# A change to a kernel

A Trainium2 kernel in Tile. Each change is traced through the code before it is run; then its result is given, and at the end why.

## The inputs

From the reference program:

~~~python
kernel_name = 'mk_adaln_ffn_d2_seqx_r8_82e8f0'
~~~

The reference program's inputs, by name, type and shape:

~~~text
x: float32 [8, 128, 512]
itok_B_0_7: int32 [8]
itok_B_3_7: int32 [8]
L0_cond_W: float32 [512, 512]
L0_cond_Wr: float32 [8, 512]
L0_cond_A: float32 [8, 16, 512]
L0_cond_B: float32 [8, 512, 16]
L0_ffn_qweight_gu: uint32 [64, 2752]
L0_ffn_qzeros_gu: uint32 [4, 344]
L0_ffn_scales_gu: float32 [4, 2752]
L0_ffn_g_idx_gu: int32 [512]
L0_ffn_qweight_down: uint32 [172, 512]
L0_ffn_qzeros_down: uint32 [10, 64]
L0_ffn_scales_down: float32 [10, 512]
L0_ffn_g_idx_down: int32 [1376]
L1_cond_weight: float32 [8, 512, 512]
L1_ffn_ln_w: float32 [512]
L1_ffn_gate_w: float32 [1792, 512]
L1_ffn_up_w: float32 [1792, 512]
L1_ffn_down_w: float32 [512, 1792]
~~~

## The kernel

This version passes the check below.

~~~python
from contextlib import ExitStack
import numpy as np
import concourse.bacc as bacc
import concourse.bass as bass
import concourse.tile as tile
from concourse import mybir
from concourse._compat import with_exitstack
from concourse.bass_utils import run_bass_kernel_spmd
from concourse.engine_type import EngineType
from concourse.masks import make_identity
F32 = mybir.dt.float32
F32R = mybir.dt.float32r
I32 = mybir.dt.int32
U32 = mybir.dt.uint32
U16 = mybir.dt.uint16
BF16 = mybir.dt.bfloat16
AF = mybir.ActivationFunctionType
ALU = mybir.AluOpType
P = 128
B, T, D = 8, 128, 512
NT = B * T
TB = 512
NTB = NT // TB
NWARM = 13
KC = D // P
E, R = 8, 16
LANG_BIAS = 5.0
SCALING = 2.0
RMS_EPS = 1e-5
INTER0 = 1376
NW = INTER0 // 8
NJ0 = 11
CH0 = [P] * 10 + [INTER0 - 10 * P]
NG_GU = 4
NG_D = 10
BLOCKS0 = [(0, 4), (4, 8), (8, 11)]
INTER1 = 1792
NJ1 = INTER1 // P
BLOCKS1 = [(0, 4), (4, 8), (8, 11), (11, 14)]
EPS = 2.0**-12
HSCALE = 1.0 - 2.0**-13
DSCALE = -EPS / (1.0 + EPS)
HLSCALE = -(1.0 + EPS) / EPS
FAR = 2.0**12
LEAST, MOST = 2.0**-60, 2.0**60
NGOOD = KC + NJ0 + 3 * (2 * NJ0 + KC)
def network(tc: tile.TileContext, a, out, by_groups, flag=None):
    with ExitStack() as ctx:
        network_in(ctx, tc, a, out, by_groups, flag)
def network_in(ctx, tc, a, out, by_groups, flag):
    nc = tc.nc
    const = ctx.enter_context(tc.tile_pool(name="const", bufs=1, side="left"))
    psum = ctx.enter_context(tc.tile_pool(name="psum", bufs=4, space=bass.MemoryType.PSUM))
    def pair(name):
        return psum.tile([P, 2, 512], F32, tag="ps", name=name)
    def bank(name):
        return pair(name)[:, 0, :]
    def banks_of(name, n):
        some = [pair(name) for _ in range(n // 2)]
        return [x[:, i, :] for x in some for i in range(2)]
    xT = const.tile([P, KC, NT], F32, name="xT")
    a3 = [const.tile([P, KC, NT], F32R, name=f"a{i}") for i in range(2)]
    cond_stack, h_stack, w1_stack, ad_stack = (ExitStack() for _ in range(4))
    cp = cond_stack.enter_context(tc.tile_pool(name="cond", bufs=1, side="right"))
    def behind(inst, other):
        info = mybir.DependencyInfo(mybir.DependencyClass.NoSync, mybir.DependencyReason.SCHED_ONLY)
        tc.add_manual_dep(inst.ins, other.ins.name, info, reason="order")
    queues = {"act": [], "dve": []}
    load = {"act": 0.0, "dve": 0.0}
    clock = [0.0]
    def charge(engine, us):
        load[engine] = max(load[engine], clock[0] - 0.3) + us
    def took(engine, n):
        return 0.1 + n / 1000 if engine == "act" else 0.15 + n / 950
    def queue(engine, name, us, fn, place=None, at=0.0):
        q = queues[engine]
        q.insert(len(q) if place is None else place, (name, us, at, fn))
    def run(engine, i):
        name, us, _, fn = queues[engine].pop(i)
        charge(engine, us)
        fn()
    def pump(slack=0.4):
        for engine, q in queues.items():
            while load[engine] < clock[0] + slack:
                now = max(load[engine], clock[0])
                ready = [i for i, task in enumerate(q) if task[2] <= now]
                if not ready:
                    break
                run(engine, ready[0])
    def flush(name):
        for engine in ("act", "dve", "act", "dve"):
            while any(task[0] == name for task in queues[engine]):
                run(engine, 0)
    def spent(n):
        clock[0] += 0.2326 * n
        pump(-0.6)
    def rescale(ps, by):
        n = ps.free_size()
        engine = min(load, key=lambda e: max(load[e], clock[0]) + took(e, n))
        charge(engine, took(engine, n))
        if engine == "act":
            nc.scalar.activation(ps, ps, AF.Copy, scale=by)
        else:
            nc.vector.tensor_scalar(ps, ps, by, None, ALU.mult)
    def queue_split(name, x, parts):
        n = x.free_size()
        hi, lo = parts[:2]
        def low():
            nc.vector.tensor_tensor(lo, x, hi.bitcast(F32), ALU.subtract)
            if len(parts) == 3:
                queue("dve", name, took("dve", n), diff, place=0)
        def diff():
            nc.vector.scalar_tensor_tensor(
                parts[2], lo.bitcast(F32), -1.0 / EPS, hi.bitcast(F32), ALU.mult, ALU.add
            )
        def high():
            nc.scalar.activation(hi, x, AF.Copy, scale=HSCALE)
            queue("dve", name, took("dve", n), low, place=0, at=load["act"] + 0.3)
        queue("act", name, took("act", n), high, place=0, at=clock[0] + 0.6)
    xsrc = a["xT"].rearrange("(c p) t -> p c t", p=P)
    wa = cp.tile([P, KC, E + E * R], F32, name="wa")
    wT = cp.tile([P, KC, D], F32, name="wT")
    bT = cp.tile([P, D], F32, name="bT")
    g_idx = const.tile([P, KC + NJ0], I32, name="g_idx")
    ids = const.tile([P, 2, B], I32, name="ids")
    shifts = const.tile([P, 2], U16, name="shifts")
    def load_x(c, tb):
        cols = slice(tb * TB, (tb + 1) * TB)
        (nc.sync, nc.scalar)[c % 2].dma_start(out=xT[:, c, cols], in_=xsrc[:, c, cols])
    nc.sync.dma_start(out=wa, in_=a["WA"])
    for c in (1, 0, 3, 2):
        load_x(c, 0)
    for half, eng in enumerate((nc.sync, nc.scalar)):
        cs = slice(2 * half, 2 * half + 2)
        eng.dma_start(out=wT[:, cs, :], in_=a["WT"][:, cs, :])
    nc.sync.dma_start(out=ids[:, 0, :], in_=a["ids0"].partition_broadcast(P))
    for c in (1, 0, 3, 2):
        load_x(c, 1)
    nc.scalar.dma_start(out=bT, in_=a["BT"])
    nc.sync.dma_start(out=shifts, in_=a["shifts"])
    nc.sync.dma_start(out=g_idx[:, :KC], in_=a["g_idx_gu"])
    nc.sync.dma_start(out=g_idx[:, KC:], in_=a["g_idx_d"])
    nc.sync.dma_start(out=ids[:, 1, :], in_=a["ids1"].partition_broadcast(P))
    ones = cp.tile([P, TB], BF16, name="ones")
    nc.vector.memset(ones, 1.0)
    idle = bank("idle")
    for _ in range(NWARM):
        nc.tensor.matmul(idle, lhsT=ones[:, :P], rhs=ones, start=True, stop=True)
    iota_p = const.tile([P, 1], I32, name="iota_p")
    nc.gpsimd.iota(iota_p, pattern=[[0, 1]], base=0, channel_multiplier=1)
    iota_e = const.tile([P, E], I32, name="iota_e")
    nc.gpsimd.iota(iota_e, pattern=[[1, E]], base=0, channel_multiplier=0)
    ident = const.tile([P, P], F32, name="ident")
    make_identity(nc, ident)
    eps = const.tile([P, 1], F32, name="eps")
    nc.gpsimd.memset(eps, RMS_EPS)
    ln_w = const.tile([P, KC], F32, name="ln_w")
    def in_range(dst, src, n, name):
        wrap = const.tile(list(src.shape), F32, name=f"wrap_{name}")
        nc.vector.tensor_scalar(wrap, src, 0.0, float(n), ALU.is_lt, ALU.mult)
        nc.vector.tensor_tensor(wrap, wrap, src, ALU.add)
        nc.vector.tensor_scalar(dst, wrap, 0.0, float(n - 1), ALU.max, ALU.min)
    idx = const.tile([P, KC + NJ0], I32, name="idx")
    row1 = const.tile([P, B], I32, name="row1")
    def indices():
        in_range(idx[:, :KC], g_idx[:, :KC], NG_GU, "gu")
        in_range(idx[:, KC:], g_idx[:, KC:], NG_D, "d")
        lora = const.tile([P, B], F32, name="lora")
        in_range(lora, ids[:, 1, :], E, "l1")
        nc.vector.scalar_tensor_tensor(
            row1, lora, float(P), iota_p.to_broadcast([P, B]), ALU.mult, ALU.add
        )
    def gather(dst, table, at):
        return nc.gpsimd.indirect_dma_start(
            out=dst,
            out_offset=None,
            in_=table,
            in_offset=bass.IndirectOffsetOnAxis(ap=at, axis=0),
        )
    ebc = iota_e[:, None, :].to_broadcast([P, TB // T, E])
    def experts(tb):
        got = []
        for i, ps in enumerate(banks_of("experts", TB // T // 2)):
            ps = ps[:, : 2 * (E + E * R)].rearrange("p (b n) -> p b n", b=2)
            for k in range(2):
                b = tb * (TB // T) + 2 * i + k
                for c in range(KC):
                    nc.tensor.matmul(
                        ps[:, k, :],
                        lhsT=xT[:, c, b * T : (b + 1) * T],
                        rhs=wa[:, c, :],
                        start=(c == 0),
                        stop=(c == KC - 1),
                    )
            got.append(ps)
        return got
    def gated(tb, banks):
        nb = TB // T
        ct = lambda shape, name, dt=F32: cp.tile(shape, dt, tag=name, bufs=2, name=name)
        logits = ct([P, nb, E], "logits")
        tok = ids[:, 0, tb * nb : (tb + 1) * nb, None]
        nc.vector.tensor_tensor(logits, tok.to_broadcast([P, nb, E]), ebc, ALU.is_equal)
        for i, ps in enumerate(banks):
            some = logits[:, 2 * i : 2 * i + 2, :]
            nc.vector.scalar_tensor_tensor(some, some, LANG_BIAS, ps[:, :, :E], ALU.mult, ALU.add)
        top = ct([P, nb, 8], "top")
        topi = ct([P, nb, 8], "topi", U32)
        for b in range(nb):
            nc.vector.max(top[:, b, :], logits[:, b, :])
            nc.vector.max_index(topi[:, b, :], top[:, b, :], logits[:, b, :])
        w = ct([P, 2, nb, 1], "w")
        dif = ct([P, nb, 1], "dif")
        ex = ct([P, nb, 1], "ex")
        nc.vector.tensor_tensor(dif, top[:, :, 1:2], top[:, :, 0:1], ALU.subtract)
        nc.scalar.activation(ex, dif, AF.Exp)
        nc.vector.tensor_scalar(dif, ex, 1.0, None, ALU.add)
        nc.vector.reciprocal(dif, dif)
        nc.vector.tensor_scalar(w[:, 0], dif, SCALING, None, ALU.mult)
        nc.vector.tensor_tensor(w[:, 1], w[:, 0], ex, ALU.mult)
        gates = ct([P, nb, E], "gates")
        second = ct([P, nb, E], "second")
        for n, g in enumerate((gates, second)):
            nc.vector.tensor_tensor(g, topi[:, :, n : n + 1].to_broadcast([P, nb, E]), ebc, ALU.is_equal)
            nc.vector.tensor_tensor(g, g, w[:, n].to_broadcast([P, nb, E]), ALU.mult)
        nc.vector.tensor_tensor(gates, gates, second, ALU.add)
        hg = ct([P, nb, E * R], "hg")
        for i, ps in enumerate(banks):
            some = slice(2 * i, 2 * i + 2)
            nc.vector.tensor_tensor(
                hg[:, some, :].rearrange("p b (e r) -> p b e r", e=E),
                ps[:, :, E:].rearrange("p b (e r) -> p b e r", e=E),
                gates[:, some, :, None].to_broadcast([P, 2, E, R]),
                ALU.mult,
            )
        return hg
    def base_of(tb):
        got = banks_of("base", KC)
        for m in range(KC):
            for c in range(KC):
                nc.tensor.matmul(
                    got[m],
                    lhsT=wT[:, c, m * P : (m + 1) * P],
                    rhs=xT[:, c, tb * TB : (tb + 1) * TB],
                    start=(c == 0),
                    stop=False,
                )
        return got
    def low_rank(base, hg):
        pg = bank("hgT")
        for i in range(TB // T):
            nc.tensor.transpose(pg[:, i * T : (i + 1) * T], hg[:, i, :], ident)
        hgT = cp.tile([P, TB], F32, tag="hgT", bufs=2, name="hgT_sb")
        nc.scalar.copy(hgT, pg)
        for m in range(KC):
            nc.tensor.matmul(
                base[m], lhsT=bT[:, m * P : (m + 1) * P], rhs=hgT, start=False, stop=True
            )
    def nibble(dst, src, s):
        nc.vector.tensor_scalar(dst, src, 4 * s, 15, ALU.logical_shift_right, ALU.bitwise_and)
    def own_nibble(dst, src, k):
        nc.vector.tensor_scalar(
            dst, src, shifts[: dst.shape[0], k // 10 : k // 10 + 1], 15,
            ALU.logical_shift_right, ALU.bitwise_and,
        )
    def zeros_gu(zq, qz, s, j0, j1):
        w = CH0[j0] // 8
        dst = zq.rearrange("p a j (s i) -> p a j s i", s=8)[:, :, :, s, :]
        src = qz[:, s // 4, :, 16 * j0 : 16 * j0 + (j1 - j0) * w]
        nibble(dst, src.rearrange("p a (j i) -> p a j i", i=w), s % 4)
    def zeros_d(zq, qz, r):
        nibble(zq[:, :, r * P : (r + 1) * P], qz, r)
    def differences(dst, wq, zq):
        nc.vector.scalar_tensor_tensor(dst, wq, 1.0, zq, ALU.subtract, ALU.subtract)
    def quantised(dst, wq, zq, n):
        differences(
            dst.rearrange("p c (h n) -> p (c h) n", n=n), wq.rearrange("p c (h n) -> p (c h) n", n=n), zq
        )
    def by_groups_of_scales():
        gu_stack = ExitStack()
        gup = gu_stack.enter_context(tc.tile_pool(name="gup", bufs=1, side="left"))
        sc = const.tile([P, 2 * NJ0, NG_GU], F32, name="sc")
        scd = const.tile([P, KC, NG_D], F32, name="scd")
        qz = gup.tile([P, 2, 2 * KC, NW], U16, name="qz")
        qws, qwds, wqs, dqs, zqs, wds, h2 = {}, {}, {}, {}, {}, {}, {}
        def load_qw(j0, j1):
            n0, n1 = 2 * P * j0, 2 * P * j0 + 2 * sum(CH0[j0:j1])
            t = gup.tile([P, KC, 4 * P], U16, tag="qw", bufs=2, name="qw")
            nc.sync.dma_start(out=t[:, :, : n1 - n0], in_=a["qw_gu"][:, :, n0:n1])
            for j in range(j0, j1):
                at = 2 * P * (j - j0)
                qws[j] = t[:, :, at : at + 2 * CH0[j]]
        pairs0 = [(j, min(j + 2, NJ0)) for j in range(0, NJ0, 2)]
        load_qw(*pairs0[0])
        nc.sync.dma_start(
            out=qz.rearrange("p h a w -> p (h a w)"), in_=a["qzb_gu"].partition_broadcast(P)
        )
        load_qw(*pairs0[1])
        nc.sync.dma_start(out=sc, in_=a["sc_gu_T"])
        nc.sync.dma_start(out=scd, in_=a["sc_d_T"])
        nc.sync.dma_start(out=ln_w, in_=a["ln_w"])
        qzd = gup.tile([P, NJ0, P], U16, name="qzd")
        nc.sync.dma_start(
            out=qzd.rearrange("p k n -> p (k n)"), in_=a["qzb_d"].partition_broadcast(P)
        )
        def queue_zeros(j0, j1, name):
            w = CH0[j0]
            zq = gup.tile([P, 2 * KC, j1 - j0, w], U16, tag="zq", bufs=2, name="zq")
            for j in range(j0, j1):
                zqs[j] = zq[:, :, j - j0, :]
            for s in range(8):
                queue("dve", name, 0.1 + 0.06 * (j1 - j0), lambda s=s: zeros_gu(zq, qz, s, j0, j1))
        def queue_weights(j, name):
            n = CH0[j]
            wq = gup.tile([P, KC, 2 * n], U16, tag="wq", bufs=2, name="wq")
            dq = gup.tile([P, KC, 2 * n], F32R, tag="dq", bufs=4, name="dq")
            dqs[j] = dq.rearrange("p c (h n) -> p c h n", n=n)
            queue("dve", name, 0.4, lambda: own_nibble(wq, qws[j], 0))
            for c in range(0, KC, 2):
                cs = slice(c, c + 2)
                zs = slice(2 * c, 2 * c + 4)
                queue(
                    "dve", name, 0.68,
                    lambda cs=cs, zs=zs: quantised(dq[:, cs], wq[:, cs], zqs[j][:, zs], n),
                )
        def load_down(k0, k1):
            qwds[k0] = gup.tile([P, k1 - k0, D], U16, tag="qwd", bufs=2, name="qwd")
            nc.sync.dma_start(out=qwds[k0], in_=a["qw_d"][:, k0:k1, :])
        def queue_down(k0, k1, name):
            nk = k1 - k0
            wq = gup.tile([P, nk, D], U16, tag="wqd", bufs=1, name="wqd")
            zq = gup.tile([P, nk, D], U16, tag="zqd", bufs=1, name="zqd")
            tail = k1 == NJ0
            whole = nk - 1 if tail else nk
            queue("dve", name, 0.18 * nk, lambda: own_nibble(wq[:, :whole], qwds[k0][:, :whole], 0))
            if tail:
                n = CH0[-1]
                queue("dve", name, 0.2, lambda: own_nibble(wq[:n, whole], qwds[k0][:n, whole], 10))
            for r in range(4):
                queue("dve", name, 0.35, lambda r=r: zeros_d(zq, qzd[:, k0:k1, :], r))
            for k in range(k0, k1):
                wds[k] = hp.tile([P, D], F32R, tag="wd", bufs=4, name="wd")
                n = CH0[k]
                queue(
                    "dve", name, 0.7,
                    lambda k=k, n=n: differences(wds[k][:n], wq[:n, k - k0], zq[:n, k - k0]),
                )
        ratio = const.tile([P, 2 * NJ0, NG_GU - 1], F32, name="ratio")
        ratio_d = const.tile([P, KC, NG_D - 1], F32, name="ratio_d")
        def ratios():
            for r, s in ((ratio, sc), (ratio_d, scd)):
                nc.vector.tensor_tensor(r, s[:, :, 1:], s[:, :, 1:], ALU.mult)
                nc.vector.tensor_scalar(r, r, LEAST**2, None, ALU.is_lt)
                nc.vector.tensor_tensor(r, r, s[:, :, 1:], ALU.add)
                nc.vector.reciprocal(r, r)
                nc.vector.tensor_tensor(r, r, s[:, :, :-1], ALU.mult)
        def gu_products(ps, j, half, c, tb):
            for i in range(2):
                nc.tensor.matmul(
                    ps,
                    lhsT=dqs[j][:, c, half, :],
                    rhs=a3[i][:, c, tb * TB : (tb + 1) * TB],
                    start=(c == 0 and i == 0),
                    stop=(i == 1),
                    skip_group_check=(c > 0),
                )
            spent(2)
        def gu_final(ps, j, half, sl, h, width):
            n = CH0[j]
            s = sc[:n, 2 * j + half, NG_GU - 1 :]
            if half == 0:
                charge("act", took("act", width))
                last_silu[0] = nc.scalar.activation(sl, ps, AF.Silu, scale=s)
            else:
                charge("dve", took("dve", width))
                nc.vector.scalar_tensor_tensor(h, ps, s, sl, ALU.mult, ALU.mult)
        def h_tiles(j):
            n = CH0[j]
            sl = gup.tile([P, 2, TB], F32, tag="sl", bufs=2, name="sl")[:n]
            h = gup.tile([P, 2, TB], F32, tag="h", bufs=2, name="h")[:n]
            h2[j] = [hp.tile([P, 2, TB], F32R, tag=f"h{i}", bufs=4, name=f"h{i}")[:n] for i in range(2)]
            return sl, h
        def gate_up_pair(j0, j1):
            sums = {(j, half): pair(("gate", "up")[half])[: CH0[j]] for j in (j0, j1) for half in range(2)}
            tiles = {j: h_tiles(j) for j in (j0, j1)}
            for c in range(KC):
                for (j, half), ps in sums.items():
                    for tb in range(NTB):
                        gu_products(ps[:, tb], j, half, c, tb)
                    if c < KC - 1:
                        rescale(ps, ratio[: CH0[j], 2 * j + half, c : c + 1])
                    else:
                        sl, h = tiles[j]
                        gu_final(ps, j, half, sl, h, 1024)
                        if half == 1:
                            queue_split(f"h{j}", h, h2[j])
                    pump()
        def gate_up_one(j):
            sums = [pair(name)[: CH0[j]] for name in ("gate", "up")]
            sl, h = h_tiles(j)
            for c in range(KC):
                for tb in range(NTB):
                    for half, ps in enumerate(sums):
                        gu_products(ps[:, tb], j, half, c, tb)
                        if c < KC - 1:
                            rescale(ps[:, tb], ratio[: CH0[j], 2 * j + half, c : c + 1])
                        else:
                            gu_final(ps[:, tb], j, half, sl[:, tb], h[:, tb], TB)
                            if half == 1:
                                queue_split(f"h{j}", h[:, tb], [x[:, tb] for x in h2[j]])
                        pump()
        def down(k0, k1):
            sums = [pair("down") for _ in range(KC)]
            last = k1 == NJ0
            for k in range(k0, k1):
                n = CH0[k]
                ends = k == k1 - 1
                group = min(k, NG_D - 1)
                def one(m, tb):
                    for i in range(2):
                        nc.tensor.matmul(
                            sums[m][:, tb],
                            lhsT=wds[k][:n, m * P : (m + 1) * P],
                            rhs=h2[k][i][:, tb],
                            start=(k == k0 and i == 0),
                            stop=(i == 1),
                            skip_group_check=(k > k0),
                        )
                    spent(2)
                def final(x, m, ps):
                    charge("dve", took("dve", ps.free_size()))
                    nc.vector.scalar_tensor_tensor(x, ps, scd[:, m, group : group + 1], x, ALU.mult, ALU.add)
                if last and ends:
                    for tb in range(NTB):
                        for m in range(KC):
                            one(m, tb)
                            final(xT[:, m, tb * TB : (tb + 1) * TB], m, sums[m][:, tb])
                            pump()
                    continue
                for m in range(KC):
                    for tb in range(NTB):
                        one(m, tb)
                    if ends:
                        final(xT[:, m, :].rearrange("p (b t) -> p b t", b=2), m, sums[m])
                    elif min(k + 1, NG_D - 1) > group:
                        rescale(sums[m], ratio_d[:, m, k : k + 1])
                    pump()
        def split_condition(tb, base):
            cols = slice(tb * TB, (tb + 1) * TB)
            for m in range(KC):
                hi, lo = (x[:, m, cols] for x in a3)
                nc.scalar.activation(hi, base[m], AF.Copy, scale=HSCALE)
                nc.vector.tensor_tensor(lo, base[m], hi.bitcast(F32), ALU.subtract)
        def verdict():
            want = const.tile([P, KC + NJ0], I32, name="want")
            nc.gpsimd.iota(want[:, :KC], pattern=[[1, KC]], base=0, channel_multiplier=0)
            nc.gpsimd.iota(want[:, KC : KC + NG_D], pattern=[[1, NG_D]], base=0, channel_multiplier=0)
            nc.gpsimd.iota(want[:, KC + NG_D :], pattern=[[0, 1]], base=NG_D - 1, channel_multiplier=0)
            good = const.tile([P, NGOOD], F32, name="good")
            nc.vector.tensor_tensor(good[:, : KC + NJ0], idx, want, ALU.is_equal)
            ns = 2 * NJ0 + KC
            ends = {}
            for name, op in (("least", ALU.min), ("most", ALU.max)):
                t = ends[name] = const.tile([P, ns], F32, name=name)
                for part, s in ((t[:, : 2 * NJ0], sc), (t[:, 2 * NJ0 :], scd)):
                    nc.vector.tensor_reduce(part, s, mybir.AxisListType.X, op, apply_absolute_value=True)
            got = [good[:, KC + NJ0 + i * ns : KC + NJ0 + (i + 1) * ns] for i in range(3)]
            nc.vector.scalar_tensor_tensor(got[0], ends["least"], FAR, ends["most"], ALU.mult, ALU.is_ge)
            nc.vector.tensor_scalar(got[1], ends["least"], LEAST, None, ALU.is_ge)
            nc.vector.tensor_scalar(got[2], ends["most"], MOST, None, ALU.is_le)
            count = const.tile([P, 2], F32, name="count")
            nc.vector.memset(count, 1.0)
            nc.vector.tensor_reduce(count[:, 1:2], good, mybir.AxisListType.X, ALU.add)
            return count
        with tc.manual_schedule(engines={EngineType.PE, EngineType.DVE, EngineType.Activation}):
            hg0 = gated(0, experts(0))
            base0 = base_of(0)
            queue_zeros(0, 4, "zeros")
            for j in range(2):
                queue_weights(j, f"w{j}")
            flush("w1")
            experts1 = experts(1)
            low_rank(base0, hg0)
            hg1 = gated(1, experts1)
            split_condition(0, base0)
            base1 = base_of(1)
            indices()
            ratios()
            count = verdict()
            low_rank(base1, hg1)
            split_condition(1, base1)
            met = bank("met")[:1, :1]
            nc.tensor.matmul(met, lhsT=count[:, 0:1], rhs=count[:, 1:2], start=True, stop=True)
            nc.vector.tensor_scalar(flag[:1], met, float(NGOOD * P), None, ALU.is_lt)
            cond_stack.close()
            first_w1()
            hp = h_stack.enter_context(tc.tile_pool(name="h0", bufs=1, side="right"))
            load_down(*BLOCKS0[0])
            load_down(*BLOCKS0[1])
            for p, (j0, j1) in enumerate(pairs0):
                if p + 2 < len(pairs0):
                    load_qw(*pairs0[p + 2])
                for j in range(j0, j1):
                    flush(f"w{j}")
                if j0 in (0, 4):
                    queue_zeros(j0 + 4, min(j0 + 8, NJ0 - 1), "zeros")
                if j0 == 8:
                    queue_zeros(10, 11, "zeros")
                block = next(((k0, k1) for k0, k1 in BLOCKS0 if k1 == j1 or k1 == j1 + 1), None)
                if block is not None and j1 - j0 == 2:
                    queue_down(*block, f"d{block[0]}")
                for j in range(j1, min(j1 + 2, NJ0)):
                    queue_weights(j, f"w{j}")
                if j1 - j0 == 2:
                    gate_up_pair(j0, j1 - 1)
                else:
                    gate_up_one(j0)
                for k0, k1 in BLOCKS0:
                    if k1 != j1:
                        continue
                    for k in range(k0, k1):
                        flush(f"h{k}")
                    flush(f"d{k0}")
                    if k0 == 0:
                        load_down(*BLOCKS0[2])
                    if k1 < NJ0:
                        down(k0, k1)
            gu_stack.close()
            open_l1()
            down(*BLOCKS0[-1])
    def in_float32():
        gp_stack = ExitStack()
        gp = gp_stack.enter_context(tc.tile_pool(name="gp", bufs=1, side="left"))
        ax = gp.tile([P, KC, NT], F32, name="ax")
        for tb in range(NTB):
            hg = gated(tb, experts(tb))
            base = base_of(tb)
            low_rank(base, hg)
            for m in range(KC):
                nc.scalar.copy(ax[:, m, tb * TB : (tb + 1) * TB], base[m])
        indices()
        cond_stack.close()
        h0 = h_stack.enter_context(tc.tile_pool(name="h0", bufs=1, side="right")).tile([P, NJ0, NT], F32, name="h0")
        sg = gp.tile([P, KC, 2 * INTER0], F32, name="sg")
        qz = gp.tile([P, 2, 2 * KC, NW], U16, name="qz")
        for c in range(KC):
            gather(sg[:, c, :], a["sc_gu"], idx[:, c : c + 1])
            for h in range(2):
                some = qz[:, h, 2 * c : 2 * c + 2, :].rearrange("p a w -> p (a w)")
                gather(some, a[f"qz_gu{h}"], idx[:, c : c + 1])
        for j in range(NJ0):
            n = CH0[j]
            cols = slice(2 * P * j, 2 * P * j + 2 * n)
            qw, wq = (gp.tile([P, KC, 2 * n], U16, tag=x, bufs=2, name=x) for x in ("qw", "wq"))
            zq = gp.tile([P, 2 * KC, 1, n], U16, tag="zq", bufs=2, name="zq")
            w = gp.tile([P, KC, 2 * n], F32, tag="w", bufs=2, name="w")
            nc.sync.dma_start(out=qw, in_=a["qw_gu"][:, :, cols])
            own_nibble(wq, qw, 0)
            for s in range(8):
                zeros_gu(zq, qz, s, j, j + 1)
            quantised(w, wq, zq[:, :, 0, :], n)
            nc.vector.tensor_tensor(w, w, sg[:, :, cols], ALU.mult)
            for tb in range(NTB):
                sums = []
                for half in range(2):
                    sums.append(bank(("gate", "up")[half])[:n])
                    for c in range(KC):
                        nc.tensor.matmul(
                            sums[half],
                            lhsT=w[:, c, half * n : (half + 1) * n],
                            rhs=ax[:, c, tb * TB : (tb + 1) * TB],
                            start=(c == 0),
                            stop=(c == KC - 1),
                        )
                t = gp.tile([P, TB], F32, tag="t", bufs=2, name="t")[:n]
                last_silu[0] = nc.scalar.activation(t, sums[0], AF.Silu)
                nc.vector.tensor_tensor(h0[:n, j, tb * TB : (tb + 1) * TB], sums[1], t, ALU.mult)
        gp_stack.close()
        with tc.tile_pool(name="gd", bufs=1, side="left") as gd:
            wd = gd.tile([P, NJ0, D], F32, name="wd")
            qzd = gd.tile([P, NJ0, P], U16, name="qzd")
            qwd = gd.tile([P, NJ0, D], U16, name="qwd")
            nc.sync.dma_start(out=qwd, in_=a["qw_d"])
            for k in range(NJ0):
                n = CH0[k]
                at = idx[:, KC + k : KC + k + 1]
                gather(wd[:, k, :], a["sc_d"], at)
                gather(qzd[:, k, :], a["qz_d"], at)
                wq, zq = (gd.tile([P, 1, D], U16, tag=x, bufs=2, name=x) for x in ("wq", "zq"))
                dq = gd.tile([P, D], F32, tag="dq", bufs=2, name="dq")
                own_nibble(wq[:n, 0], qwd[:n, k], k)
                for r in range(4):
                    zeros_d(zq[:n], qzd[:n, k : k + 1, :], r)
                differences(dq[:n], wq[:n, 0], zq[:n, 0])
                nc.vector.tensor_tensor(wd[:n, k, :], wd[:n, k, :], dq[:n], ALU.mult)
            for tb in range(NTB):
                cols = slice(tb * TB, (tb + 1) * TB)
                for m in range(KC):
                    ps = bank("down0")
                    for k in range(NJ0):
                        nc.tensor.matmul(
                            ps,
                            lhsT=wd[: CH0[k], k, m * P : (m + 1) * P],
                            rhs=h0[: CH0[k], k, cols],
                            start=(k == 0),
                            stop=(k == NJ0 - 1),
                        )
                    nc.vector.tensor_tensor(xT[:, m, cols], xT[:, m, cols], ps, ALU.add)
        h_stack.close()
        nc.sync.dma_start(out=ln_w, in_=a["ln_w"])
        first_w1()
        open_l1()
    w3, w1s, wgus, pools = {}, {}, {}, {}
    last_silu = [None]
    def load_w1(b):
        w1s[b] = pools["w1"].tile([P, KC * D], F32, tag="w1", bufs=3, name="w1")
        gather(w1s[b], a["w1"], row1[:, b : b + 1])
    def load_wgu(j):
        wgus[j] = pools["l1"].tile([P, KC, 2 * P], F32, tag="wgu", bufs=2, name="wgu")
        nc.sync.dma_start(out=wgus[j], in_=a["wgu1"][j])
    def weights(parts, raw, name=None, soon=True, at=0.0):
        hi, lo, di = parts
        n = raw.free_size()
        def high():
            nc.scalar.activation(hi, raw, AF.Copy, scale=HSCALE)
        def scaled():
            nc.scalar.activation(raw, raw, AF.Copy, scale=1.0 / EPS)
            if name is not None:
                for i, fn in enumerate((low, diff)):
                    queue("dve", name, took("dve", n), fn, place=i if soon else None, at=load["act"] + 0.3)
        def low():
            nc.vector.scalar_tensor_tensor(lo, hi.bitcast(F32), -1.0 / EPS, raw, ALU.mult, ALU.add)
        def diff():
            nc.vector.tensor_tensor(di, hi.bitcast(F32), lo.bitcast(F32), ALU.subtract)
        if name is None:
            for fn in (high, scaled, low, diff):
                fn()
        else:
            for i, fn in enumerate((high, scaled)):
                queue("act", name, took("act", n), fn, place=i if soon else None, at=at)
    def prepare(j, name=None):
        w3[j] = [
            pools["l1"].tile([P, KC, 2 * P], F32R, tag=f"w{i}", bufs=2, name=f"w{i}") for i in range(3)
        ]
        weights(w3[j], wgus.pop(j), name)
    def first_w1():
        pools["w1"] = w1_stack.enter_context(tc.tile_pool(name="w1", bufs=1, side="right"))
        for b in range(3):
            load_w1(b)
    def open_l1():
        pools["l1"] = ctx.enter_context(tc.tile_pool(name="l1", bufs=1, side="left"))
        pools["ad"] = ad_stack.enter_context(tc.tile_pool(name="ad", bufs=1, side="left"))
        a3.append(pools["l1"].tile([P, KC, NT], F32R, name="a2"))
        for j in range(2):
            load_wgu(j)
    if by_groups:
        by_groups_of_scales()
    else:
        in_float32()
    h_stack.close()
    root = const.tile([P, 1], F32, name="root")
    behind(nc.scalar.activation(root, eps, AF.Sqrt), last_silu[0])
    for j in range(2):
        prepare(j)
        load_wgu(j + 2)
    l1, ad = pools["l1"], pools["ad"]
    last_root = [None]
    def adapt(b):
        ps = bank("adapt")
        wt = w1s.pop(b)
        for c in range(KC):
            nc.tensor.matmul(
                ps,
                lhsT=xT[:, c, b * T : (b + 1) * T],
                rhs=wt[:, c * D : (c + 1) * D],
                start=(c == 0),
                stop=(c == KC - 1),
            )
        sq = ad.tile([P, D], F32, tag="t0", bufs=2, name="sq")
        ss = ad.tile([P, 1], F32, tag="ss", bufs=3, name="ss")
        nc.scalar.activation(sq, ps, AF.Square, accum_out=ss)
        last_root[0] = nc.scalar.activation(ss, ss, AF.Sqrt, bias=eps, scale=1.0 / D)
        nc.vector.reciprocal(ss, ss)
        nx = ad.tile([P, D], F32, tag="t1", bufs=2, name="nx")
        nc.vector.tensor_scalar(nx, ps, ss, None, ALU.mult)
        return nx
    def normed(b, nx):
        pt = bank("nxT")
        for c in range(KC):
            nc.tensor.transpose(pt[:, c * T : (c + 1) * T], nx[:, c * P : (c + 1) * P], ident)
        raw = ad.tile([P, KC, T], F32, tag="raw", bufs=2, name="raw")
        nc.vector.tensor_tensor(
            raw,
            pt.rearrange("p (c t) -> p c t", c=KC),
            ln_w[:, :, None].to_broadcast([P, KC, T]),
            ALU.mult,
        )
        hi, lo, di = (x[:, :, b * T : (b + 1) * T] for x in a3)
        nc.scalar.activation(hi, raw, AF.Copy, scale=HSCALE)
        nc.vector.tensor_tensor(lo, raw, hi.bitcast(F32), ALU.subtract)
        nc.vector.scalar_tensor_tensor(
            di, lo.bitcast(F32), -1.0 / EPS, hi.bitcast(F32), ALU.mult, ALU.add
        )
    prev = None
    for b in range(B):
        nx = adapt(b)
        if b + 3 < B:
            load_w1(b + 3)
        if prev is not None:
            normed(b - 1, prev)
        prev = nx
    behind(nc.scalar.activation(root, root, AF.Silu), last_root[0])
    w1_stack.close()
    f1 = ctx.enter_context(tc.tile_pool(name="f1", bufs=1, side="right"))
    load["act"] = load["dve"] = clock[0]
    d3, h3 = {}, {}
    def gu_sums(ps, j, half, tb, which):
        for i in which:
            for c in range(KC):
                nc.tensor.matmul(
                    ps,
                    lhsT=w3[j][i][:, c, half * P : (half + 1) * P],
                    rhs=a3[i][:, c, tb * TB : (tb + 1) * TB],
                    start=(i == 2 and c == 0),
                    stop=(c == KC - 1 and i != 0),
                    skip_group_check=(i != 2),
                )
        spent(KC * len(which))
    def gu_done(ps, half, sl, h):
        n = ps.free_size()
        if half == 0:
            charge("act", took("act", n))
            nc.scalar.activation(sl, ps, AF.Silu, scale=1.0 + EPS)
        else:
            charge("dve", took("dve", n))
            nc.vector.scalar_tensor_tensor(h, ps, 1.0 + EPS, sl, ALU.mult, ALU.mult)
    def begin_chunk(j):
        sums = [pair(name) for name in ("gate", "up")]
        sl, h = (f1.tile([P, 2, TB], F32, tag=x, bufs=2, name=x) for x in ("sl", "h"))
        h3[j] = [f1.tile([P, 2, TB], F32R, tag=f"h{i}", bufs=4, name=f"h{i}") for i in range(3)]
        return j, sums, sl, h
    def gate_up(chunk, tbs=slice(0, NTB), between=None):
        j, sums, sl, h = chunk
        for which in ((2,), (0, 1)):
            for half in range(2):
                for tb in range(tbs.start, tbs.stop):
                    gu_sums(sums[half][:, tb], j, half, tb, which)
                if which == (2,):
                    rescale(sums[half][:, tbs], DSCALE)
                else:
                    gu_done(sums[half][:, tbs], half, sl[:, tbs], h[:, tbs])
                pump()
            if between is not None:
                between()
                between = None
        if tbs.stop == NTB:
            queue_split(f"h{j}", h, h3[j])
    def load_down(j0, j1):
        raws = {}
        for k0 in range(j0, j1, 2):
            k1 = min(k0 + 2, j1)
            raws[k0, k1] = fd.tile([P, 2, D], F32, tag="wd", bufs=2, name="wd1")[:, : k1 - k0]
            nc.sync.dma_start(out=raws[k0, k1], in_=a["wd1"][:, k0:k1, :])
        return raws
    def prepare_down(raws):
        for (k0, k1), raw in raws.items():
            t = [fd.tile([P, 2, D], F32R, tag=f"d{i}", bufs=2, name=f"d{i}")[:, : k1 - k0] for i in range(3)]
            for k in range(k0, k1):
                d3[k] = [x[:, k - k0] for x in t]
            weights(t, raw, "down", soon=False, at=clock[0] + 8.0)
    def down(j0, j1):
        sums = [pair("down") for _ in range(KC)]
        last = j1 == NJ1
        def one(m, tb, j, which):
            for i in which:
                nc.tensor.matmul(
                    sums[m][:, tb],
                    lhsT=d3[j][i][:, m * P : (m + 1) * P],
                    rhs=h3[j][i][:, tb],
                    start=(i == 0 and j == j0),
                    stop=(j == j1 - 1 and i != 0),
                    skip_group_check=(i == 2),
                )
            spent(len(which))
        def done(m, x, ps):
            charge("dve", took("dve", ps.free_size()))
            nc.vector.scalar_tensor_tensor(x, ps, -EPS, x, ALU.mult, ALU.add)
        for js in (range(j0, j1 - 1), range(j1 - 1, j1)):
            for m in range(KC):
                for tb in range(NTB):
                    for j in js:
                        one(m, tb, j, (0, 1))
                if j1 - 1 in js:
                    rescale(sums[m], HLSCALE)
                pump()
        halves = [slice(0, 1), slice(1, 2)] if last else [slice(0, 2)]
        for tbs in halves:
            for m in range(KC):
                for tb in range(tbs.start, tbs.stop):
                    for j in range(j0, j1):
                        one(m, tb, j, (2,))
                x = xT[:, m, :].rearrange("p (b t) -> p b t", b=NTB)[:, tbs]
                done(m, x, sums[m][:, tbs])
                if last:
                    cols = slice(tbs.start * TB, tbs.stop * TB)
                    eng = (nc.scalar, nc.sync)[m % 2]
                    eng.dma_start(out=out[m * P : (m + 1) * P, cols], in_=xT[:, m, cols])
                pump()
    with tc.manual_schedule(engines={EngineType.PE, EngineType.DVE, EngineType.Activation}):
        for j0, j1 in BLOCKS1:
            for j in range(j0, j1):
                if j > 0 and j + 1 < NJ1:
                    prepare(j + 1, f"w{j + 1}")
                    if j + 3 < NJ1:
                        load_wgu(j + 3)
                flush(f"w{j}")
                if j == 0:
                    two = [begin_chunk(i) for i in range(2)]
                    first, second = slice(0, 1), slice(1, 2)
                    gate_up(two[0], first, between=lambda: normed(B - 1, prev))
                    ad_stack.close()
                    fd = ctx.enter_context(tc.tile_pool(name="fd", bufs=1, side="left"))
                    gate_up(two[1], first)
                    gate_up(two[0], second)
                    gate_up(two[1], second)
                elif j > 1:
                    flush(f"h{j - 2}")
                    gate_up(begin_chunk(j))
                if j == max(j0, 1):
                    prepare_down(load_down(j0, j1))
            flush("down")
            for j in range(j0, j1):
                flush(f"h{j}")
            down(j0, j1)
@with_exitstack
def adaln_ffn_kernel(ctx: ExitStack, tc: tile.TileContext, a, out):
    nc = tc.nc
    outer = ctx.enter_context(tc.tile_pool(name="outer", bufs=1, side="left"))
    flag = outer.tile([P, 1], I32, name="flag")
    network(tc, a, out, True, flag)
    again = nc.values_load(flag[:1, :], min_val=0, max_val=1)
    with tc.If(again > 0, preferred_fallthrough_block=False, name="again"):
        network(tc, a, out, False)
def hidden_order(w, axis):
    return by_nibbles(w, axis, [16] * KC)
def by_nibbles(w, axis, words):
    w = np.moveaxis(np.asarray(w), axis, 0)
    parts, at = [], 0
    for n in words:
        part = w[at : at + 8 * n]
        parts.append(part.reshape(n, 8, *w.shape[1:]).swapaxes(0, 1).reshape(part.shape))
        at += 8 * n
    return np.moveaxis(np.concatenate(parts), 0, axis)
def x_order(w, axis):
    w = np.moveaxis(np.asarray(w), axis, 0)
    rest = w.shape[1:]
    w = np.moveaxis(w.reshape(64, 2, 4, *rest), (2, 1), (0, 1)).reshape(D, *rest)
    return np.moveaxis(w, 0, axis)
def x_order_undone(w):
    return np.moveaxis(w.reshape(4, 2, 64, -1), (0, 1), (2, 1)).reshape(D, -1)
def pairs(w):
    w = np.ascontiguousarray(w).astype("<u4").view("<u2")
    return w.reshape(w.shape[0], -1, 2).transpose(0, 2, 1)
def inner_order(w, axis):
    return by_nibbles(w, axis, [n // 8 for n in CH0])
def by_partition(qw, words):
    halves = pairs(qw)
    chunks_, at = [], 0
    for n in words:
        part = np.concatenate([halves[at : at + n, s // 4] for s in range(8)])
        chunks_.append(np.pad(part, ((0, P - len(part)), (0, 0)), mode="edge"))
        at += n
    return np.stack(chunks_, axis=1)
def by_output(s):
    s = np.pad(s, ((0, 0), (0, -s.shape[1] % P)), mode="edge")
    return s.reshape(len(s), -1, P).transpose(2, 1, 0)
def gate_up_order(w):
    n = w.shape[0]
    gate, up = (inner_order(h, 1) for h in (w[:, :INTER0], w[:, INTER0:]))
    cols = []
    for j, width in enumerate(CH0):
        cols += [gate[:, P * j : P * j + width], up[:, P * j : P * j + width]]
    return np.concatenate(cols, axis=1).reshape(n, 2 * INTER0)
def chunks(w):
    return w.reshape(-1, P, w.shape[1]).transpose(1, 0, 2)
def laid_out(i):
    sc = gate_up_order(i["L0_ffn_scales_gu"])
    sc_halves = [inner_order(h, 1) for h in (i["L0_ffn_scales_gu"][:, :INTER0], i["L0_ffn_scales_gu"][:, INTER0:])]
    sc_d = x_order(i["L0_ffn_scales_down"], 1)
    qz = pairs(i["L0_ffn_qzeros_gu"])
    qz_d = np.ascontiguousarray(pairs(i["L0_ffn_qzeros_down"])).reshape(NG_D, P)
    g_d = np.pad(inner_order(i["L0_ffn_g_idx_down"], 0), (0, P - CH0[10]), mode="edge")
    gate, up = (i[k].reshape(NJ1, P, KC, P).transpose(0, 3, 2, 1) for k in ("L1_ffn_gate_w", "L1_ffn_up_w"))
    p = np.arange(P)
    d = {
        "xT": x_order(i["x"].reshape(NT, D), 1).T,
        "ids0": i["itok_B_0_7"],
        "ids1": i["itok_B_3_7"],
        "WT": chunks(x_order(hidden_order(i["L0_cond_W"], 0), 1).T),
        "WA": chunks(
            x_order(np.concatenate([i["L0_cond_Wr"], i["L0_cond_A"].reshape(E * R, D)]), 1).T
        ),
        "BT": hidden_order(i["L0_cond_B"], 1).transpose(0, 2, 1).reshape(E * R, D),
        "shifts": np.stack([4 * (p // 16 % 4), 4 * (p // 12 % 4)], axis=1).astype(np.uint16),
        "qw_gu": by_partition(gate_up_order(i["L0_ffn_qweight_gu"]), [16] * KC),
        "qz_gu0": qz[:, 0],
        "qz_gu1": qz[:, 1],
        "qzb_gu": qz.transpose(1, 0, 2).reshape(-1),
        "sc_gu": sc,
        "sc_gu_T": np.stack([by_output(h) for h in sc_halves], axis=2).reshape(P, 2 * NJ0, NG_GU),
        "g_idx_gu": hidden_order(i["L0_ffn_g_idx_gu"], 0).reshape(KC, P).T,
        "qw_d": by_partition(x_order(i["L0_ffn_qweight_down"], 1), [n // 8 for n in CH0]),
        "qz_d": qz_d,
        "qzb_d": np.concatenate([qz_d, qz_d[-1:]]).reshape(-1),
        "sc_d": sc_d,
        "sc_d_T": by_output(sc_d),
        "g_idx_d": g_d.reshape(NJ0, P).T,
        "w1": x_order(i["L1_cond_weight"], 2).transpose(0, 2, 1).reshape(E, KC, P, D).transpose(0, 2, 1, 3).reshape(E * P, KC * D),
        "ln_w": i["L1_ffn_ln_w"].reshape(KC, P).T,
        "wgu1": np.stack([gate, up], axis=3).reshape(NJ1, P, KC, 2 * P),
        "wd1": chunks(x_order(i["L1_ffn_down_w"], 0).T),
    }
    return {k: np.ascontiguousarray(v) for k, v in d.items()}
def kernel(**inputs):
    laid = laid_out({k: np.asarray(v) for k, v in inputs.items()})
    nc = bacc.Bacc("TRN2", target_bir_lowering=False, num_devices=1)
    arrays, aps = {}, {}
    for name, v in laid.items():
        arrays[f"in_{name}"] = v
        aps[name] = nc.dram_tensor(
            f"in_{name}", v.shape, mybir.dt.from_np(v.dtype), kind="ExternalInput"
        ).ap()
    out = nc.dram_tensor("out_0", (D, NT), F32, kind="ExternalOutput").ap()
    with tile.TileContext(nc) as tc:
        adaln_ffn_kernel(tc, aps, out)
    r = run_bass_kernel_spmd(nc, [arrays], core_ids=[0])
    got = np.asarray(r.results[0]["out_0"])
    return np.ascontiguousarray(x_order_undone(got).reshape(D, B, T).transpose(1, 2, 0))
~~~

## The check

Each version is built for the chip and then run in the instruction-level simulator with its race detector on. The run must end, and the outputs must be finite and agree with the reference within bounds. A version can fail by a data race, a semaphore race, a deadlock, NaN or inf, wrong values, a read of memory that it has not written, or a refusal by the build. The simulator fills memory that was never written with NaN and refuses most reads of bytes that still belong to an earlier tile. Tile gives a tile its slot at its first write; tiles of one tag take their slots in the order in which the code first writes them, while other ready work may be reordered; a deadlock over slots is found when the kernel is built. The race detector takes semaphore waits and drains, with what follows from them, as order. Queue order serves between TensorE's matmuls and transposes, except in the row-tile case below; on another engine it does not order a compute instruction's write after an earlier compute instruction's read, whatever the distance. It also counts as data races, when nothing orders them, two engines on one PSUM bank and 32-partition quadrant, reads included; two matmuls from different row tiles of one tiling mode into one bank and quadrant; and two Pool instructions in which different Q7 cores both read or both write the same 16 partitions, the cores being counted from each operand's start partition. A wait on an engine's compute instruction covers its earlier compute instructions. Most reads of SBUF or PSUM bytes last written under another tensor's name are refused, padding included.

## Change 1, to the kernel above

~~~diff
--- before.py
+++ after.py
@@ -41,6 +41,7 @@
 HSCALE = 1.0 - 2.0**-13
 DSCALE = -EPS / (1.0 + EPS)
 HLSCALE = -(1.0 + EPS) / EPS
+OVER = 0.5
 FAR = 2.0**12
 LEAST, MOST = 2.0**-60, 2.0**60
 NGOOD = KC + NJ0 + 3 * (2 * NJ0 + KC)
@@ -75,25 +76,26 @@
     def queue(engine, name, us, fn, place=None, at=0.0):
         q = queues[engine]
         q.insert(len(q) if place is None else place, (name, us, at, fn))
-    def run(engine, i):
+    def run(engine, i, base=None):
         name, us, _, fn = queues[engine].pop(i)
-        charge(engine, us)
+        load[engine] = max(load[engine], clock[0] - 0.3 if base is None else base) + us
         fn()
-    def pump(slack=0.4):
+    def pump(base, limit):
         for engine, q in queues.items():
-            while load[engine] < clock[0] + slack:
-                now = max(load[engine], clock[0])
+            while True:
+                now = max(load[engine], base)
                 ready = [i for i, task in enumerate(q) if task[2] <= now]
-                if not ready:
+                if not ready or now + q[ready[0]][1] > limit:
                     break
-                run(engine, ready[0])
+                run(engine, ready[0], base)
     def flush(name):
         for engine in ("act", "dve", "act", "dve"):
             while any(task[0] == name for task in queues[engine]):
                 run(engine, 0)
     def spent(n):
+        base = clock[0]
         clock[0] += 0.2326 * n
-        pump(-0.6)
+        pump(base, clock[0] + OVER)
     def rescale(ps, by):
         n = ps.free_size()
         engine = min(load, key=lambda e: max(load[e], clock[0]) + took(e, n))
@@ -366,6 +368,7 @@
             spent(2)
         def gu_final(ps, j, half, sl, h, width):
             n = CH0[j]
+            flush(f"h{j - 2}")
             s = sc[:n, 2 * j + half, NG_GU - 1 :]
             if half == 0:
                 charge("act", took("act", width))
@@ -393,7 +396,6 @@
                         gu_final(ps, j, half, sl, h, 1024)
                         if half == 1:
                             queue_split(f"h{j}", h, h2[j])
-                    pump()
         def gate_up_one(j):
             sums = [pair(name)[: CH0[j]] for name in ("gate", "up")]
             sl, h = h_tiles(j)
@@ -407,7 +409,6 @@
                             gu_final(ps[:, tb], j, half, sl[:, tb], h[:, tb], TB)
                             if half == 1:
                                 queue_split(f"h{j}", h[:, tb], [x[:, tb] for x in h2[j]])
-                        pump()
         def down(k0, k1):
             sums = [pair("down") for _ in range(KC)]
             last = k1 == NJ0
@@ -434,7 +435,6 @@
                         for m in range(KC):
                             one(m, tb)
                             final(xT[:, m, tb * TB : (tb + 1) * TB], m, sums[m][:, tb])
-                            pump()
                     continue
                 for m in range(KC):
                     for tb in range(NTB):
@@ -443,7 +443,6 @@
                         final(xT[:, m, :].rearrange("p (b t) -> p b t", b=2), m, sums[m])
                     elif min(k + 1, NG_D - 1) > group:
                         rescale(sums[m], ratio_d[:, m, k : k + 1])
-                    pump()
         def split_condition(tb, base):
             cols = slice(tb * TB, (tb + 1) * TB)
             for m in range(KC):
@@ -639,7 +638,7 @@
                 queue("act", name, took("act", n), fn, place=i if soon else None, at=at)
     def prepare(j, name=None):
         w3[j] = [
-            pools["l1"].tile([P, KC, 2 * P], F32R, tag=f"w{i}", bufs=2, name=f"w{i}") for i in range(3)
+            pools["l1"].tile([P, KC, 2 * P], F32R, tag=f"w{i}", bufs=3, name=f"w{i}") for i in range(3)
         ]
         weights(w3[j], wgus.pop(j), name)
     def first_w1():
@@ -748,7 +747,6 @@
                     rescale(sums[half][:, tbs], DSCALE)
                 else:
                     gu_done(sums[half][:, tbs], half, sl[:, tbs], h[:, tbs])
-                pump()
             if between is not None:
                 between()
                 between = None
@@ -791,7 +789,6 @@
                         one(m, tb, j, (0, 1))
                 if j1 - 1 in js:
                     rescale(sums[m], HLSCALE)
-                pump()
         halves = [slice(0, 1), slice(1, 2)] if last else [slice(0, 2)]
         for tbs in halves:
             for m in range(KC):
@@ -804,14 +801,14 @@
                     cols = slice(tbs.start * TB, tbs.stop * TB)
                     eng = (nc.scalar, nc.sync)[m % 2]
                     eng.dma_start(out=out[m * P : (m + 1) * P, cols], in_=xT[:, m, cols])
-                pump()
     with tc.manual_schedule(engines={EngineType.PE, EngineType.DVE, EngineType.Activation}):
         for j0, j1 in BLOCKS1:
             for j in range(j0, j1):
-                if j > 0 and j + 1 < NJ1:
-                    prepare(j + 1, f"w{j + 1}")
-                    if j + 3 < NJ1:
-                        load_wgu(j + 3)
+                if j + 2 < NJ1:
+                    flush(f"w{j + 1}")
+                    prepare(j + 2, f"w{j + 2}")
+                    if j + 4 < NJ1:
+                        load_wgu(j + 4)
                 flush(f"w{j}")
                 if j == 0:
                     two = [begin_chunk(i) for i in range(2)]
@@ -821,8 +818,9 @@
                     fd = ctx.enter_context(tc.tile_pool(name="fd", bufs=1, side="left"))
                     gate_up(two[1], first)
                     gate_up(two[0], second)
+                elif j == 1:
                     gate_up(two[1], second)
-                elif j > 1:
+                else:
                     flush(f"h{j - 2}")
                     gate_up(begin_chunk(j))
                 if j == max(j0, 1):
~~~

### Trace

1. Hunks in order.
   - `OVER = 0.5` is a Python constant.
   - `run` takes an optional `base`, and `pump(base, limit)` changes when queued ACT and DVE tasks are emitted. `spent` becomes its only caller.
   - `gu_final` gains `flush(f"h{j - 2}")`, touching level-0 tags `h`, `h0`, `h1`.
   - `pump()` goes from `gate_up_pair`, `gate_up_one`, level-0 `down` (twice), `gate_up` and level-1 `down` (twice).
   - Tags `w0..w2` in pool `l1` go from 2 to 3 bufs.
   - The main loop prepares chunk `j + 2` and loads `wgu` for `j + 4`.
   - `gate_up(two[1], second)` moves to `j == 1`, and `elif j > 1` becomes `else`.

2. Does any caller keep the old signature? The old code calls `pump` in `spent` and at seven other places. The diff removes all seven and rewrites `spent`, so no call lacks arguments. The new `while True` either breaks or pops a task. A level-0 split task pushes at most two further tasks, and `weights` pushes two, so the loop ends.

3. Can a changed emission time put a task before its producer? In `weights`, `high` and `scaled` share one `at` and stand in that order, so `ready[0]` takes `high` first. `low` and `diff` are queued only inside `scaled`, with equal `at`, and keep their order. In `queue_split`, `low` is queued inside `high` and `diff` inside `low`. The level-0 tasks for zeros, weights and down all have `at=0.0`, so `ready[0]` keeps their relative order when it skips a split task that is not ready. Producers come first on every path.

4. Could order within a tag break for the level-1 down tiles? Both tiles of a block get `at=clock[0] + 8.0` and are appended. Their DVE tasks get `load["act"] + 0.3`, and `run` only raises that load: `max(load, base) + us`, or the `clock - 0.3` form. The first tile therefore never becomes ready later than the second.

5. Level-0 `h` has 2 bufs. Pair (0,1) fills both slots. At pair (2,3) the last `c` writes `h` of chunk 2, which needs the readers of chunk 0's `h` already on the ACT and DVE queues. With fewer pumps, might they still sit in a Python list? `gu_final` now starts with `flush(f"h{j - 2}")`: j=2 flushes `h0`, j=3 flushes `h1`. At j=10, `flush("h8")` frees the slot for the single chunk. For j=0 and 1 the names `h-2` and `h-1` match nothing. The flush passes act, dve, act, dve, so `high`, `low` and (with three parts) `diff` are all emitted.

6. `pump` may also run queued weight tasks. Are their slots obtainable? `dq` has 4 bufs; while pair (4,5) runs, tasks for 6 and 7 need the slots of 2 and 3, whose matmuls were issued in the previous pair. `wds` of 4..7 need slots read by `down(0, 4)`, already emitted before pair (6,7)'s tasks are queued. `zqs` for (8,10) needs the slot of (0,4), and `flush("w3")` came at j0=2. None points forward on a manual queue.

7. Level-0 `h2` tags have 4 bufs. Chunk 4's split comes after `down(0, 4)`, and before each `down` the loop flushes `h{k}` and `d{k0}`. At the end `h8..h10` and `d8` are flushed too, leaving nothing for level 1.

8. Level-1 `w` slots. The prelude fills w3[0] and w3[1].
   - j=0: `flush("w1")` finds nothing; w3[2] takes the third slot.
   - j=1: `flush("w2")`, then w3[3] needs w3[0]. Its last reader is `gate_up(two[0], second)`, which remains in the j=0 branch.
   - j=2: w3[4] needs w3[1], whose last reader is now `gate_up(two[1], second)`, emitted at j=1.
   - j=7: w3[9] needs w3[6], read at j=6.
   - j=11: w3[13] needs w3[10], read at j=10, followed by `down(8, 11)`.

   Every reader precedes the new first write. `flush(f"w{j + 1}")` also keeps first writes of one tag in chunk order.

9. `wgu` has 2 bufs. The prelude leaves 2 and 3 loaded. At j=0 the load of 4 waits for the tasks reading 2, emitted by `flush("w2")` at j=1 at the latest. At j=1 the load of 5 waits for 3's tasks, flushed at j=2. The last load is 13 at j=9 and the last `prepare` is 13 at j=11, so each `wgus.pop` finds its key. The awaited tasks depend on earlier loads and earlier matmuls only, so the SP queue closes no cycle.

10. The move at j=0/1. `two` and `second` are set at j=0 and survive. Both chunks' four pairs fill the eight PSUM banks once two[1] starts, and the `nxT` pair is read by `normed` before two[1]'s first matmul. Between j=0 and j=1 only flushes run, with no new PSUM tile. At j=2, `begin_chunk(2)` can take the pairs of chunk 0, and `flush("h0")` precedes its `h` write. The a3 columns of batch 7 are written by `normed` in `between`, before either `second` half. `fd` opens at j=0 before `load_down` at the end of j=1.

11. Level-1 `h3` has 4 bufs: chunk 4's split follows `down(0, 4)`, and all `h{j}` of a block are flushed before its `down`. `d` tiles are written after the earlier block's `down`.

12. Space in bytes per partition, at the `f1` plus `fd` peak.
   - `const`: xT 16384, a0 and a1 32768, and small tiles rounded up to 32 B: 2784 (ident 512, good 384, sc 352, ratio 288, and the rest). Sum 51936; `flag` adds 32, giving 51968.
   - `l1`: a2 16384, wgu 2 x 4096, w0..w2 9 x 4096 = 36864; sum 61440.
   - `fd`: wd 8192, d0..d2 24576; sum 32768.
   - `f1`: sl 8192, h 8192, h0..h2 12 x 4096 = 49152; sum 65536.

   Total 211712. The Trainium skill's SBUF page gives 224 KiB active less 16 KiB of DMA scratch, about 208 KiB. That leaves about 1,100 bytes. Small builder constants, if any, are not printed; thirty 32-byte tiles would still fit. With `ad` (about 12 KiB) in place of `fd` the sum is lower, and the level-0 peak, 51968 + 86144 + 24576 + 40960 = 203648, is unchanged.

13. Values and bank conflicts: the arithmetic and start/stop flags are untouched. The moved tasks work in SBUF only, and queue order on DVE or ACT is not relied on, since Tile places waits for the dependencies.

14. Weighing: no data, slot or ordering fault was found. The riskiest new access is `high` writing w3[3] into w3[0]'s slot, closed by `gate_up(two[0], second)` staying in the j=0 branch. The tightest point is space, closed by about 1,100 bytes. The version is expected to pass, with a build refusal for space as the main remaining risk.

Verdict before the run: it passes the check (chance of passing: 84 in 100).

### Result

The version passed the check.

## Why change 1 passed

A near version deadlocked:

~~~text
DeadlockException: Deadlock detected!
Tile w1_1347 (needed by I-1350, InstDMACopy from kernel.py::176) is waiting for a slot of tag 'w1' (without tag= or offset=, a tile's tag is its name) of pool 'w1' (bufs=3); all of that tag's slots are held by w1_386, w1_390, w1_394.
Tile h_535 (needed by I-625, InstTensorScalarPtr from kernel.py::377) is waiting for a slot of tag 'h' (without tag= or offset=, a tile's tag is its name) of pool 'gup' (bufs=2); all of that tag's slots are held by h_417, h_421.
[cut]
~~~

From that version to this one:

~~~diff
--- before.py
+++ after.py
@@ -369,4 +369,5 @@
         def gu_final(ps, j, half, sl, h, width):
             n = CH0[j]
+            flush(f"h{j - 2}")
             s = sc[:n, 2 * j + half, NG_GU - 1 :]
             if half == 0:
@@ -804,8 +805,9 @@
         for j0, j1 in BLOCKS1:
             for j in range(j0, j1):
-                if j > 0 and j + 1 < NJ1:
-                    prepare(j + 1, f"w{j + 1}")
-                    if j + 3 < NJ1:
-                        load_wgu(j + 3)
+                if j + 2 < NJ1:
+                    flush(f"w{j + 1}")
+                    prepare(j + 2, f"w{j + 2}")
+                    if j + 4 < NJ1:
+                        load_wgu(j + 4)
                 flush(f"w{j}")
                 if j == 0:
@@ -817,6 +819,7 @@
                     gate_up(two[1], first)
                     gate_up(two[0], second)
+                elif j == 1:
                     gate_up(two[1], second)
-                elif j > 1:
+                else:
                     flush(f"h{j - 2}")
                     gate_up(begin_chunk(j))
~~~

The riskiest place is level-0 tag `h`, with `bufs=2` and readers that sit in Python lists until emitted. `h, bufs=2` slots go to chunks 0 and 1; chunk 2's first write is the `scalar_tensor_tensor(h, ps, s, sl, ...)` in `gu_final`. PE, DVE and Activation run under `tc.manual_schedule`, so a reader on DVE emitted after that write stays behind it.

In this version `gu_final` first runs `flush(f"h{j - 2}")`. That emits `high` on ACT and then `low` on DVE, the last readers of chunk `j - 2`, before the new write.

The near version lacks that line. The new `pump(base, limit)` starts a task only if it fits under `clock[0] + OVER`, and the later `pump()` calls are gone, so nothing guarantees that the readers are out. The message shows it: `h_535`, needed by I-625 `InstTensorScalarPtr`, waits while `h_417` and `h_421` hold both slots; likely chunk 2 against chunks 0 and 1. The `w1_1347` wait is likely downstream, since its slots free only after level-0 work.

The deciding rule comes from the code's fixed order and the message: under the manual schedule, a slot's last reader on an engine must be emitted before the next tile's first write on that engine. In the earlier passing kernel `pump()` after each step, with slack 0.4 and no fit test, likely drained the readers in time. The build finds this deadlock, so no program reaches a chip.

The trace in hindsight. The forecast was right. Step 5 decided it: it asks whether chunk 0's readers may still be in a Python list and closes on `flush(f"h{j - 2}")`, the line whose absence deadlocked. One step is false. Step 10 says "only flushes run" between j=0 and j=1; `prepare(3, "w3")` and `load_wgu(5)` run there too, and neither takes a PSUM tile. The space total of step 12 recounts to 211712 of about 212,800 bytes, leaving about 1,100; its doubt over unprinted builder constants is settled for this build by the pass. The slot orders in steps 8 and 9 recount correctly.

To carry over. When a change limits or removes the calls that emit deferred tasks under a manual schedule, check for each rotating tag that every queued reader of the old tile is forced out before the next tile's first write on those engines.
